# A change to a kernel

A Trainium2 kernel in Tile. Each change is traced through the code before it is run; then its result is given, and at the end why.

## The inputs

From the reference program:

~~~python
kernel_name = 'mk_prb_d1_jaxref_r4_2f3741'
_drawn_inputs = setup_inputs
def setup_inputs(seed: int=0):
    np.random.seed(seed)
    _w = jnp.asarray
    def _L0_attn_setup():
        import jax, jax.numpy as jnp
        import numpy as np
        B, N, C, H = (8, 1024, 256, 16)
        D = C // H
        EPS = 1e-12
        def _l2norm(x):
            n = jnp.sqrt(jnp.sum(x * x, axis=-1, keepdims=True))
            return x / jnp.maximum(n, EPS)
        key = jax.random.key(seed)
        ks = jax.random.split(key, 5)
        return {'x': jax.random.normal(ks[0], (B, N, C), dtype=jnp.float32), 'qkv_w': jax.random.normal(ks[1], (C, 3 * C), dtype=jnp.float32) * 0.02, 'qkv_b': jax.random.normal(ks[2], (3 * C,), dtype=jnp.float32) * 0.02, 'proj_w': jax.random.normal(ks[3], (C, C), dtype=jnp.float32) * 0.02, 'proj_b': jax.random.normal(ks[4], (C,), dtype=jnp.float32) * 0.02}
    _L0_attn_in = _L0_attn_setup()
    def _L0_ffn_setup():
        import jax, jax.numpy as jnp
        import numpy as np
        HIDDEN = 256
        INTER = 1024
        key = jax.random.key(seed)
        k1, k2, k3, k4, k5 = jax.random.split(key, 5)
        hidden_states = jax.random.normal(k1, (4, 512, HIDDEN), dtype=jnp.float32)
        W1 = jax.random.normal(k2, (HIDDEN, INTER), dtype=jnp.float32) * (1.0 / np.sqrt(HIDDEN))
        b1 = jax.random.normal(k3, (INTER,), dtype=jnp.float32) * 0.02
        W2 = jax.random.normal(k4, (INTER, HIDDEN), dtype=jnp.float32) * (1.0 / np.sqrt(INTER))
        b2 = jax.random.normal(k5, (HIDDEN,), dtype=jnp.float32) * 0.02
        return {'hidden_states': hidden_states, 'W1': W1, 'b1': b1, 'W2': W2, 'b2': b2}
    _L0_ffn_in = _L0_ffn_setup()
    _d = {'L0_attn_x': _L0_attn_in['x'], 'L0_attn_qkv_w': _L0_attn_in['qkv_w'], 'L0_attn_qkv_b': _L0_attn_in['qkv_b'], 'L0_attn_proj_w': _L0_attn_in['proj_w'], 'L0_attn_proj_b': _L0_attn_in['proj_b'], 'L0_ffn_W1': _L0_ffn_in['W1'], 'L0_ffn_b1': _L0_ffn_in['b1'], 'L0_ffn_W2': _L0_ffn_in['W2'], 'L0_ffn_b2': _L0_ffn_in['b2']}
    _x0 = _d['L0_attn_x']
    _d['L0_attn_x'] = jax.random.normal(jax.random.fold_in(jax.random.key(seed), 1), (8, 1024, 256), dtype=_x0.dtype)
    del _x0
    return _d
def setup_inputs(seed=0):
    import zlib
    import numpy as np
    out = dict(_drawn_inputs(seed))
    spreads = {}
    factors = {'L0_attn_proj_b': 6.418, 'L0_ffn_b1': 8.0, 'L0_ffn_b2': 6.418}
    for name, (base, spread) in spreads.items():
        noise = np.random.default_rng([zlib.crc32(name.encode()), seed]).standard_normal(out[name].shape)
        drawn = base * np.exp(spread * noise) if base else spread * noise
        out[name] = jnp.asarray(drawn.astype(out[name].dtype))
    for name, factor in factors.items():
        out[name] = (out[name] * factor).astype(out[name].dtype)
    return out
~~~

## The kernel

This version passes the check below.

~~~python
from contextlib import ExitStack
import concourse.bass as bass
import concourse.tile as tile
from concourse import mybir
from concourse.bass import ts
from concourse.masks import make_identity
from concourse._compat import with_exitstack
F32 = mybir.dt.float32
AF = mybir.ActivationFunctionType
ALU = mybir.AluOpType
AX = mybir.AxisListType
@with_exitstack
def kernel_body(
    ctx: ExitStack,
    tc: tile.TileContext,
    x: bass.AP,
    qkv_w: bass.AP,
    qkv_b: bass.AP,
    proj_w: bass.AP,
    proj_b: bass.AP,
    w1: bass.AP,
    b1: bass.AP,
    w2: bass.AP,
    b2: bass.AP,
    out: bass.AP,
):
    nc = tc.nc
    P = 128
    B, N, C = x.shape
    H, D = 16, 16
    assert H * D == C
    INTER = w1.shape[1]
    NT = N // P
    HT = NT // 2
    HN = N // 2
    KC = C // P
    FC = INTER // P
    G = P // D
    S = 32
    R = P // S
    NP, HP = NT // 2, HT // 2
    WARM = 15
    LN_EPS = 1e-5
    L2_EPS = 1e-12
    const = ctx.enter_context(tc.tile_pool(name="const", bufs=1))
    big = ctx.enter_context(tc.tile_pool(name="big", bufs=2))
    one = ctx.enter_context(tc.tile_pool(name="one", bufs=1))
    work = ctx.enter_context(tc.tile_pool(name="work", bufs=2))
    small = ctx.enter_context(tc.tile_pool(name="small", bufs=2))
    psum = ctx.enter_context(tc.tile_pool(name="psum", bufs=7, space=bass.MemoryType.PSUM))
    ps_mix = ctx.enter_context(tc.tile_pool(name="ps_mix", bufs=1, space=bass.MemoryType.PSUM))
    CJ = C // R
    def rows_v(v, b, n):
        return v[b].rearrange("(n p t) c -> n p t c", n=2, p=P)[n]
    def squares_v(v, b, n, j):
        return v[b].rearrange("(n s r t) (j c) -> n j s r t c", n=2, s=S, r=R, j=R)[n, j]
    def bank(shape, name):
        return psum.tile(shape, F32, tag="bank", name=name)
    xs, xqs, xns, xnTs, xSs, hTs, qks, qTs, mixes, Ms, hSs = ({} for _ in range(11))
    def load(b, cuts=(0, HT, NT)):
        if b not in xs:
            xs[b] = xns[b] = one.tile([P, NT, C], F32, tag=f"x{b % 2}", name=f"x_{b}")
        for i, j in zip(cuts, cuts[1:]):
            n = i // HT
            nc.sync.dma_start(
                out=xs[b][:, i:j, :],
                in_=rows_v(x, min(b, B - 1), n)[:, i - n * HT : j - n * HT, :],
            )
    def load_squares(b, halves=(0, 1)):
        xqs[b] = one.tile([P, 2, R, HT, CJ], F32, tag="xq", name=f"xq_{b}")
        for n in halves:
            for j in range(R):
                nc.sync.dma_start(out=xqs[b][ts(j, S), n], in_=squares_v(x, b, n, j))
    ctx.enter_context(tc.manual_schedule())
    wqkv_sb = const.tile([P, KC, 3 * C], F32, tag="wqkv", name="wqkv_sb")
    qkvb_sb = const.tile([P, 3 * C], F32, tag="qkvb", name="qkvb_sb")
    def load_wqkv(cols, queue=nc.sync):
        for k in range(KC):
            queue.dma_start(out=wqkv_sb[:, k, cols], in_=qkv_w[ts(k, P), cols])
    def load_qkvb(cols):
        nc.sync.dma_start(out=qkvb_sb[:, cols], in_=qkv_b[cols].partition_broadcast(P))
    of_qk, of_v = slice(0, 2 * C), slice(2 * C, 3 * C)
    load(0, (0, 1, 2, 4))
    load_qkvb(of_qk)
    load(0, (4, 6, 8))
    b1_rows = one.tile([FC, P], F32, tag="gT", name="b1_rows")
    nc.sync.dma_start(out=b1_rows, in_=b1.rearrange("(k p) -> k p", p=P))
    w1_sb = const.tile([P, KC, INTER], F32, tag="w1", name="w1_sb")
    for k in range(KC):
        nc.sync.dma_start(out=w1_sb[:, k, :], in_=w1[ts(k, P), :])
    load_wqkv(of_v)
    load_qkvb(of_v)
    projw_sb = const.tile([P, KC, C], F32, tag="projw", name="projw_sb")
    w2_sb = const.tile([P, FC, C], F32, tag="w2", name="w2_sb")
    ob = const.tile([P, 3, 2], F32, tag="ob", name="ob")
    def load_halves(dst, w):
        src = w.rearrange("(k p) (j m c) -> m j p k c", p=P, m=2, c=S)
        for m in range(2):
            for j in range(R):
                nc.sync.dma_start(out=dst[:, :, (m * R + j) * S : (m * R + j + 1) * S], in_=src[m, j])
    def load_rest():
        load_halves(projw_sb, proj_w)
        load_halves(w2_sb, w2)
        for i, v in enumerate((proj_b, b2)):
            for j in range(R):
                nc.sync.dma_start(
                    out=ob[ts(j, S), i, :],
                    in_=v.rearrange("(j m c) -> j c m", m=2, c=S)[j],
                )
    mean = one.tile([P, P], F32, tag="Mt", name="mean")
    nc.vector.memset(mean, 1.0 / P)
    ident = const.tile([P, P], F32, tag="ident", name="ident")
    make_identity(nc, ident)
    eps_sb = const.tile([P, 1], F32, tag="eps", name="eps_sb")
    nc.vector.memset(eps_sb, LN_EPS)
    root = const.tile([P, 1], F32, tag="root", name="root")
    nc.scalar.activation(root, eps_sb, AF.Sqrt)
    load_wqkv(of_qk, nc.scalar)
    ones = const.tile([P, 1], F32, tag="ones", name="ones")
    nc.vector.memset(ones, 1.0)
    blk = const.tile([P, G], F32, tag="blk", name="blk")
    nc.vector.tensor_reduce(blk, ident.rearrange("p (g d) -> p g d", d=D), AX.X, ALU.add)
    def sums_of_b(eng, blocks, t):
        b11, b12, b21, b22 = blocks
        for dst, p, q in (
            (t[0], b12, b11), (t[1], b22, t[0]), (b12, b22, b12), (t[2], b21, t[1]),
        ):
            eng.tensor_tensor(dst, p, q, ALU.subtract)
    def sums_of_a(eng, blocks, s1, s2, s4, s3=True):
        a11, a12, a21, a22 = blocks
        eng.tensor_tensor(s1, a21, a22, ALU.add)
        eng.tensor_tensor(s2, s1, a11, ALU.subtract)
        eng.tensor_tensor(s4, a12, s2, ALU.subtract)
        if s3:
            eng.tensor_tensor(a21, a11, a21, ALU.subtract)
    HM, FH, HC = INTER // 2, FC // 2, C // 2
    w1t = const.tile([P, 3, HM], F32, tag="w1t", name="w1t")
    w2t = const.tile([P, 3, FH, HC], F32, tag="w2t", name="w2t")
    def sums_of_w1():
        sums_of_b(
            nc.gpsimd, [w1_sb[:, k, ts(m, HM)] for k in range(2) for m in range(2)],
            [w1t[:, i, :] for i in range(3)],
        )
    def sums_of_w2():
        sums_of_b(
            nc.gpsimd, [w2_sb[:, ts(k, FH), ts(m, HC)] for k in range(2) for m in range(2)],
            [w2t[:, i, :, :] for i in range(3)],
        )
        nc.gpsimd.tensor_tensor(ob[:, 2, :], ob[:, 0, :], ob[:, 1, :], ALU.add)
    def halves(tt):
        return [tt[:, k, ts(n, HP), :, :] for n in range(2) for k in range(2)]
    def sums_of_x(b, part):
        a11, a12, a21, a22 = halves(xnTs[b])
        if part == 0:
            xSs[b] = [
                one.tile([P, HP, P, 2], F32, tag=f"xS{i}", name=f"xS{i}_{b}") for i in (1, 2)
            ]
            s1, s2 = xSs[b]
            nc.gpsimd.tensor_tensor(s1, a21, a22, ALU.add)
            nc.gpsimd.tensor_tensor(s2, s1, a11, ALU.subtract)
            if b > 0:
                s3_of_x(b)
        else:
            s4 = one.tile([P, HP, P, 2], F32, tag="xS4", name=f"xS4_{b}")
            nc.gpsimd.tensor_tensor(s4, a12, xSs[b][1], ALU.subtract)
            xSs[b].append(s4)
    def s3_of_x(b):
        a11, a12, a21, a22 = halves(xnTs[b])
        nc.gpsimd.tensor_tensor(a21, a11, a21, ALU.subtract)
    stats = {}
    def norm_stats(b, tiles):
        for _ in norm_stats_steps(b, tiles):
            pass
    def norm_stats_steps(b, tiles):
        xt, n = xs[b], len(tiles)
        st = work.tile([P, NT, 6], F32, tag="st", name=f"st_{b}_{tiles[0]}")[:, :n, :]
        mv = small.tile([P, NT, 2], F32, tag="mv", name=f"mv_{b}_{tiles[0]}")[:, :n, :]
        for i, t in enumerate(tiles):
            nc.vector.bn_stats(st[:, i, :], xt[:, t, :])
            yield
        for i in range(n):
            nc.vector.bn_aggr(mv[:, i, :], st[:, i, :])
        rstd = small.tile([P, NT], F32, tag="rstd", name=f"rstd_{b}_{tiles[0]}")[:, :n]
        nc.scalar.activation(rstd, mv[:, :, 1], AF.Sqrt, bias=eps_sb)
        for i, t in enumerate(tiles):
            stats[b, t] = i, mv, rstd
        yield
    def norm_scale(b, tiles, on_act):
        i, mv, rstd = stats[b, tiles[0]]
        nc.vector.reciprocal(rstd, rstd)
        if on_act:
            nmr = small.tile([P, NT], F32, tag="nmr", name=f"nmr_{b}_{i}")[:, : len(tiles)]
            nc.vector.scalar_tensor_tensor(nmr, mv[:, :, 0], -1.0, rstd, ALU.mult, ALU.mult)
            for t in tiles:
                stats[b, t] += (nmr,)
    def norm_apply(b, tiles):
        for t in tiles:
            xt, xn = xs[b][:, t, :], xns[b][:, t, :]
            i, mv, rstd, *nmr = stats.pop((b, t))
            if nmr:
                nc.scalar.activation(
                    xn, xt, AF.Identity, bias=nmr[0][:, i : i + 1], scale=rstd[:, i : i + 1]
                )
            else:
                nc.vector.tensor_scalar(
                    xn, xt, mv[:, i, 0:1], rstd[:, i : i + 1], ALU.subtract, ALU.mult
                )
    def turn_on_pe(dst, src, name, halves=(0, 1), copies=(nc.scalar.copy, nc.scalar.copy)):
        for h in halves:
            for kc in range(KC):
                tp = bank([P, HT, P], f"tp{name}_{h}_{kc}")
                for i in range(HT):
                    nc.tensor.transpose(tp[:, i, :], src[:, h * HT + i, ts(kc, P)], ident)
                copies[kc](
                    dst[:, kc, ts(h, HP), :, :].rearrange("p u m w -> p u w m"),
                    tp.rearrange("p (u w) m -> p u w m", w=2),
                )
    def turn(dst, src, name):
        sq = one.tile([P, R, KC, NP, S, 2], F32, tag="turn", name=f"turn_{name}")
        src = src[:, :, 0:C].rearrange("p (u w) (k j s) -> p j k u w s", w=2, k=KC, s=S)
        for j in range(R):
            nc.vector.transpose(sq[:, j, :, :, :, :].rearrange("p k u s w -> p k u w s"), src[:, j])
            for r in range(R):
                nc.sync.dma_start(
                    out=dst[ts(j, S), :, :, ts(r, S), :], in_=sq[ts(r, S), j, :, :, :, :]
                )
            yield
    turns = {}
    def turn_x(b):
        if b not in xnTs:
            xnTs[b] = big.tile([P, KC, NP, P, 2], F32, tag="xnT", name=f"xnT_{b}")
            turns["x", b] = turn(xnTs[b], xns[b], f"x_{b}")
        next(turns["x", b])
    def project(b, within={}, behind={}, held_to=0):
        xnT = xnTs[b]
        if b not in qks:
            qks[b] = one.tile([P, NT, 2 * C], F32, tag="qk", name=f"qk_{b}")
        qk = qks[b]
        late, held = [], []
        for h in range(2):
            ss = small.tile([P, HT, 2 * H], F32, tag="ssk" if h else "ssq", name=f"ss_{b}_{h}", bufs=1)
            for s in range(2):
                norms_of[b, h, s] = ss[:, :, ts(s, H)]
            for i in range(HT):
                t = h * HT + i
                pq = bank([P, 512], f"pq_{b}_{t}")
                for kc in range(KC):
                    nc.tensor.matmul(
                        pq, xnT[:, kc, t // 2, :, t % 2], wqkv_sb[:, kc, 0 : 2 * C],
                        start=(kc == 0), stop=(kc == KC - 1), skip_group_check=True,
                    )
                    if kc == 0:
                        within.get(t, lambda: None)()
                nc.vector.tensor_tensor(qk[:, t, :], pq, qkvb_sb[:, 0 : 2 * C], ALU.add)
                def square(t=t, ss=ss, i=i):
                    sq = work.tile([P, 2 * C], F32, tag="yt", name=f"sq_{b}_{t}")
                    nc.scalar.activation(sq, qk[:, t, :], AF.Square)
                    return lambda: nc.vector.tensor_reduce(
                        ss[:, i, :], sq.rearrange("p (g d) -> p g d", d=D), AX.X, ALU.add
                    )
                held.append(square)
                while held and t >= held_to:
                    late.append(held.pop(0)())
                    while len(late) > 1:
                        late.pop(0)()
                behind.get(t, lambda: None)()
        while late:
            late.pop(0)()
    norms_of = {}
    def invert(ss):
        nc.vector.tensor_scalar_max(ss, ss, L2_EPS * L2_EPS)
        nc.scalar.activation(ss, ss, AF.Sqrt)
        nc.vector.reciprocal(ss, ss)
    def norms_of_first(s):
        parts = [norms_of[0, h, s] for h in range(2)]
        for p in parts:
            nc.vector.tensor_scalar_max(p, p, L2_EPS * L2_EPS)
        yield
        for p in parts:
            nc.scalar.activation(p, p, AF.Sqrt)
        yield
        for p in parts:
            nc.vector.reciprocal(p, p)
        yield
    wt = const.tile([P, 3, C], F32, tag="wt", name="wt")
    dbias = const.tile([P, C], F32, tag="dbias", name="dbias")
    def sums_of_wqk():
        nc.gpsimd.tensor_tensor(dbias, qkvb_sb[:, 0:C], qkvb_sb[:, C : 2 * C], ALU.subtract)
        sums_of_b(
            nc.gpsimd, [wqkv_sb[:, k, ts(m, C)] for k in range(2) for m in range(2)],
            [wt[:, i, :] for i in range(3)],
        )
    def part_of_qk(b, n, g, m):
        return qks[b][:, n * HT + 2 * g : n * HT + 2 * g + 2, ts(m, C)]
    def squares_of(b, n, g, m, ss):
        sq = work.tile([P, 2, C], F32, tag="yt", name=f"sq_{b}_{n}_{g}_{m}")
        nc.scalar.activation(sq, part_of_qk(b, n, g, m), AF.Square)
        return lambda: nc.vector.tensor_reduce(
            ss[:, n * HT + 2 * g : n * HT + 2 * g + 2, :],
            sq.rearrange("p w (g d) -> p w g d", d=D), AX.X, ALU.add,
        )
    def project_by_sums(b):
        xnT, xS = xnTs[b], xSs[b]
        qks[b] = one.tile([P, NT, 2 * C], F32, tag="qk", name=f"qk_{b}")
        ss = small.tile([P, NT, H], F32, tag="ssk", name=f"ssk_{b}", bufs=1)
        a11, a12, s3, a22 = halves(xnT)
        s1, s2, s4 = xS
        b11, t3, b21, b22 = (wqkv_sb[:, k, ts(m, C)] for k in range(2) for m in range(2))
        t1, t2, t4 = (wt[:, i, :] for i in range(3))
        bq, bk = (
            qkvb_sb[:, ts(m, C)].unsqueeze(1).to_broadcast([P, 2, C]) for m in range(2)
        )
        def mm(dst, a, rhs, g, start, stop):
            for w in range(2):
                nc.tensor.matmul(
                    dst[:, w, :], a[:, g, :, w], rhs, start=start and w == 0, stop=stop,
                    skip_group_check=True,
                )
        def add(dst, p, q):
            nc.vector.tensor_tensor(dst, p, q, ALU.add)
            return dst
        def tmp(name, g):
            pool = work if name == "u2" else one
            return pool.tile([P, 2, C], F32, tag=name, name=f"{name}_q_{b}_{g}")
        banks = []
        for g, order in enumerate(("cade", "aedc")):
            banks.append({s: bank([P, 2, C], f"pq{s}_{b}_{g}") for s in order})
        u2s, late = [], []
        for g in range(2):
            a, c_, d, e = (banks[g][s] for s in "acde")
            mm(a, a11, b11, g, True, False)
            u1 = add(tmp("u1", g), a, bk)
            mm(e, s1, t1, g, True, False)
            mm(c_, s2, t2, g, True, True)
            u2 = add(tmp("u2", g), c_, u1)
            u2s.append(u2)
            mm(d, s3, t3, g, True, False)
            u3 = add(tmp("u3", g), d, u2)
            add(part_of_qk(b, 1, g, 1), e, u3)
            while late:
                late.pop(0)()
            late.append(squares_of(b, 1, g, 1, ss))
        for g in range(2):
            a, c_, d, e = (banks[g][s] for s in "acde")
            mm(a, a12, b21, g, False, True)
            add(part_of_qk(b, 0, g, 0), a, bq)
            mm(d, a22, t4, g, False, True)
            add(part_of_qk(b, 1, g, 0), d, u2s[g])
            mm(e, s4, b22, g, False, True)
            add(part_of_qk(b, 0, g, 1), e, u2s[g])
            while late:
                late.pop(0)()
            late.append(squares_of(b, 0, g, 1, ss))
        late.pop(0)()
        q1 = qks[b][:, HT:NT, 0:C]
        nc.gpsimd.tensor_tensor(
            q1, q1, dbias.unsqueeze(1).to_broadcast([P, HT, C]), ALU.add
        )
        invert(ss)
        for h in range(2):
            norms_of[b, h, 1] = ss[:, ts(h, HT), :]
            scale(nc.gpsimd, b, h, 1)
    def norms_of_q(b):
        ss = small.tile([P, NT, H], F32, tag="ssq", name=f"ssq_{b}", bufs=1)
        late = []
        for n in range(2):
            for g in range(2):
                late.append(squares_of(b, n, g, 0, ss))
                if len(late) == 2:
                    late.pop(0)()
        late.pop(0)()
        invert(ss)
        for h in range(2):
            norms_of[b, h, 0] = ss[:, ts(h, HT), :]
    def scale(eng, b, h, s):
        part = qks[b][:, ts(h, HT), ts(s, C)].rearrange("p t (g d) -> p t g d", d=D)
        eng.tensor_tensor(
            part, part,
            norms_of[b, h, s].unsqueeze(3).to_broadcast([P, HT, H, D]), ALU.mult,
        )
    def scale_q(b, h):
        scale(nc.vector, b, h, 0)
    def turn_q(b):
        if b not in qTs:
            qTs[b] = one.tile([P, KC, NP, P, 2], F32, tag="qT", name=f"qT_{b}")
            turns["q", b] = turn(qTs[b], qks[b], f"q_{b}")
        next(turns["q", b])
    def fold_bias_of_v():
        wv = wqkv_sb[:, :, of_v]
        of_rows = bank([P, C], "of_rows")
        nc.tensor.matmul(of_rows, mean, wv[:, 0, :], start=True, stop=True)
        yield
        a = one.tile([P, C], F32, tag="ksum", name="a")
        nc.vector.scalar_tensor_tensor(
            a, qkvb_sb[:, of_v], 1.0 / P, of_rows, ALU.mult, ALU.subtract
        )
        yield
        nc.vector.tensor_tensor(wv, wv, a.unsqueeze(1).to_broadcast([P, KC, C]), ALU.add)
        yield
    def shift(b):
        part = xns[b][:, :, 0:P]
        nc.scalar.activation(part, part, AF.Identity, bias=ones)
    def mix_g(b):
        qk, xn = qks[b], xns[b]
        gp = ps_mix.tile([P, KC, C], F32, tag="mix", name=f"gp_{b}")
        for f in range(KC):
            for t in range(NT):
                nc.tensor.matmul(
                    gp[:, f, :], xn[:, t, ts(f, P)], qk[:, t, C : 2 * C],
                    start=(t == 0), stop=(t == NT - 1),
                )
        gT = one.tile([P, KC, C], F32, tag="gT", name=f"gT_{b}")
        nc.scalar.copy(gT, gp)
        mixes[b] = gT
    gsums = {}
    def blocks_of_xn(b):
        return [xns[b][:, ts(n, HT), ts(f, P)] for f in range(KC) for n in range(2)]
    def blocks_of_kn(b):
        return [
            qks[b][:, ts(n, HT), C + f * P : C + (f + 1) * P] for n in range(2) for f in range(KC)
        ]
    def g_sums(b, part):
        a11, a12, a21, a22 = blocks_of_xn(b)
        b11, b12, b21, b22 = blocks_of_kn(b) if part else [None] * 4
        def tile_of(tag, name):
            return one.tile([P, HT, P], F32, tag=tag, name=f"g{name}_{b}")
        def sub(dst, p, q, op=ALU.subtract):
            nc.gpsimd.tensor_tensor(dst, p, q, op)
        if part == 0:
            s2 = tile_of("gs2", "s2")
            sub(a21, a11, a21)
            sub(s2, a22, a21)
            gsums[b] = [s2]
        elif part == 1:
            gs = one.tile([P, 4, HT, P], F32, tag="turn", name=f"gs_{b}")
            s1, s4, t1, t2 = (gs[:, i] for i in range(4))
            sub(t1, b12, b11)
            sub(s1, gsums[b][0], a11, ALU.add)
            sub(t2, b22, t1)
            sub(b12, b22, b12)
            gsums[b] += [s1, s4, t1, t2]
        else:
            s2, s1, s4, t1, t2 = gsums[b]
            t4 = tile_of("u1", "t4")
            sub(t4, b21, t2)
            sub(s4, a12, s2)
            gsums[b] = [s1, s2, s4, t1, t2, t4]
    def mix_g_by_sums(b):
        a11, a12, s3, a22 = blocks_of_xn(b)
        b11, t3, b21, b22 = blocks_of_kn(b)
        s1, s2, s4, t1, t2, t4 = gsums.pop(b)
        a = ps_mix.tile([P, P], F32, tag="mix", name=f"gpa_{b}")
        c_, d, e = (bank([P, P], f"gp{s}_{b}") for s in "cde")
        us = one.tile([P, 3, P], F32, tag="u3", name=f"u_g_{b}")
        def mm(dst, l, r, start, stop):
            for t in range(HT):
                nc.tensor.matmul(
                    dst, l[:, t, :], r[:, t, :], start=start and t == 0,
                    stop=stop and t == HT - 1, skip_group_check=True,
                )
        def add(dst, p, q):
            nc.vector.tensor_tensor(dst, p, q, ALU.add)
        mm(a, a11, b11, True, False)
        nc.scalar.copy(us[:, 0], a)
        mm(e, s1, t1, True, False)
        mm(c_, s2, t2, True, True)
        add(us[:, 1], c_, us[:, 0])
        mm(d, s3, t3, True, False)
        add(us[:, 2], d, us[:, 1])
        gT = one.tile([P, KC, C], F32, tag="gT", name=f"gT_{b}")
        add(gT[:, 1, P:C], e, us[:, 2])
        mm(a, a12, b21, False, True)
        nc.scalar.copy(gT[:, 0, 0:P], a)
        mm(d, a22, t4, False, True)
        add(gT[:, 1, 0:P], d, us[:, 1])
        mm(e, s4, b22, False, True)
        add(gT[:, 0, P:C], e, us[:, 1])
        mixes[b] = gT
    def mix_kv(b):
        gT = mixes.pop(b)
        kvp = ps_mix.tile([P, KC, P], F32, tag="mix", name=f"kvp_{b}")
        for c in range(KC):
            cols = slice(2 * C + c * P, 2 * C + (c + 1) * P)
            for f in range(KC):
                nc.tensor.matmul(
                    kvp[:, c, :], wqkv_sb[:, f, cols], gT[:, f, ts(c, P)],
                    start=(f == 0), stop=(f == KC - 1),
                )
        kvm = one.tile([P, KC, P], F32, tag="Mt", name=f"kvm_{b}")
        for c in range(KC):
            nc.vector.tensor_tensor(
                kvm[:, c, :].rearrange("p (g d) -> p g d", d=D),
                kvp[:, c, :].rearrange("p (g d) -> p g d", d=D),
                blk.unsqueeze(2).to_broadcast([P, G, D]), ALU.mult,
            )
        mixes[b] = kvm
    def mix_m(b):
        kvm = mixes.pop(b)
        mp = ps_mix.tile([P, KC, C], F32, tag="mix", name=f"mp_{b}")
        for c in range(KC):
            nc.tensor.matmul(mp[:, c, :], kvm[:, c, :], projw_sb[:, c, :], start=True, stop=True)
        M = one.tile([P, KC, C], F32, tag="M", name=f"M_{b}")
        Mt = one.tile([P, 3, HC], F32, tag="Mt", name=f"Mt_{b}")
        Ms[b] = M, Mt
        nc.vector.tensor_copy(M, mp)
        sums_of_b(
            nc.gpsimd, [M[:, k, ts(m, HC)] for k in range(2) for m in range(2)],
            [Mt[:, i, :] for i in range(3)],
        )
    def hidden(b):
        xnT, xS = xnTs[b], xSs[b]
        hT = one.tile([P, FC, NP, P, 2], F32, tag="hT", name=f"hT_{b}")
        hTs[b] = hT
        a11, a12, s3, a22 = halves(xnT)
        s1, s2, s4 = xS
        hSs[b] = hS = one.tile([P, 3, FH + 1, HP, P, 2], F32, tag="hS", name=f"hS_{b}")
        def mm(dst, lhsT, rhs, start, stop):
            nc.tensor.matmul(dst, lhsT, rhs, start=start, stop=stop, skip_group_check=True)
        def block(i, n, m):
            return hT[:, i + m * FH, ts(n, HP), :, :]
        def relu(i, n, m, src):
            fc = i + m * FH
            nc.scalar.activation(
                block(i, n, m), src, AF.Relu, bias=b1_sb[:, fc : fc + 1]
            )
        def add(dst, p, q):
            nc.vector.tensor_tensor(dst, p, q, ALU.add)
            return dst
        def tmp(name):
            pool = work if name[:2] == "u2" else one
            return pool.tile([P, HP, P, 2], F32, tag=name[:2], name=f"{name}_{b}")
        held = {}
        def first(i):
            a, c_, d = (bank([P, HP, P, 2], f"ph{s}_{b}_{i}") for s in "acd")
            lo = ts(i, P)
            mm(a, w1_sb[:, 0, lo], a11, True, False)
            u1 = tmp(f"u1_{i}")
            nc.scalar.copy(u1, a)
            mm(c_, w1t[:, 1, lo], s2, True, True)
            u2 = add(tmp(f"u2_{i}"), c_, u1)
            mm(d, w1_sb[:, 0, HM + i * P : HM + (i + 1) * P], s3, True, False)
            u3 = add(tmp(f"u3_{i}"), d, u2)
            held[i] = [a, d, u2, u3]
        def fifth(i):
            e = bank([P, HP, P, 2], f"phe_{b}_{i}")
            mm(e, w1t[:, 0, ts(i, P)], s1, True, False)
            relu(i, 1, 1, add(block(i, 1, 1), e, held[i].pop()))
            held[i].append(e)
        def last(i):
            a, d, u2, e = held.pop(i)
            lo = ts(i, P)
            mm(a, w1_sb[:, 1, lo], a12, False, True)
            relu(i, 0, 0, a)
            mm(d, w1t[:, 2, lo], a22, False, True)
            relu(i, 1, 0, add(block(i, 1, 0), d, u2))
            mm(e, w1_sb[:, 1, HM + i * P : HM + (i + 1) * P], s4, False, True)
            relu(i, 0, 1, add(block(i, 0, 1), e, u2))
        def sums_of_h(i):
            sums_of_a(
                nc.vector if b == B - 1 and i == FH - 1 else nc.gpsimd,
                [block(i, n, k) for n in range(2) for k in range(2)],
                *(hS[:, s, i] for s in range(3)),
            )
        by_sums = b < B - 1
        small_steps = first_steps(b) if b == 0 else later_steps(b)
        steps = [lambda: first(0), lambda: fifth(0)]
        for i in range(FH):
            if i + 1 < FH:
                steps += [lambda i=i: first(i + 1)]
            steps += [lambda i=i: last(i)]
            if i + 1 < FH:
                steps += [lambda i=i: fifth(i + 1)]
        of_h = {3: (0,), 6: (1,), 9: () if by_sums else (2,), 11: (2, 3) if by_sums else (3,)}
        for n, step in enumerate(steps):
            step()
            if by_sums and n == 10:
                sums_of_x(b + 1, 0)
            if by_sums and n == 11:
                sums_of_x(b + 1, 1)
            for i in of_h.get(n, ()):
                sums_of_h(i)
            for small in small_steps.get(n, ()):
                small()
    def first_steps(b):
        lo, hi, fold = range(HT), range(HT, NT), fold_bias_of_v()
        of_k, of_q = norms_of_first(1), norms_of_first(0)
        return {
            0: [lambda: load_squares(b), lambda: norm_apply(b + 1, lo)],
            1: [lambda: next(of_k)] * 3 + [lambda h=h: scale(nc.gpsimd, b, h, 1) for h in range(2)],
            2: [lambda: shift(b)],
            4: [
                lambda: norm_stats(b + 1, hi), lambda: norm_scale(b + 1, hi, True),
                lambda: norm_apply(b + 1, hi), lambda: next(of_q), lambda: next(of_q),
                lambda: next(of_q), lambda: mix_g(b), lambda: next(fold),
            ] + [lambda: turn_x(b + 1)] * R,
            5: [sums_of_w2, lambda: next(fold), lambda: next(fold)],
            6: [lambda: shift(b + 1), lambda: scale_q(b, 0)],
            7: [lambda: mix_kv(b)],
            8: [lambda: g_sums(b + 1, 0), lambda: scale_q(b, 1)],
            10: [lambda: mix_m(b)],
            11: [lambda: load(b + 2)],
        }
    def later_steps(b):
        return {
            0: [lambda: g_sums(b + 1, 0)] if b + 1 < B else [],
            1: [lambda: mix_kv(b)],
            2: [lambda: scale_q(b, 0)],
            3: [lambda: scale_q(b, 1)],
            4: [lambda: mix_m(b)],
            5: [lambda: turn_q(b)],
            6: [lambda: turn_q(b)],
            7: [lambda: turn_q(b)],
            8: [lambda: turn_q(b)],
            11: [lambda: sums_of_q(b)],
        }
    def sums_of_q(b):
        sums_of_a(
            nc.vector if b == B - 1 else nc.gpsimd,
            halves(qTs[b]), *(hSs[b][:, s, FH] for s in range(3)),
        )
    def product(dst, lhs, rhs, start, stop):
        for n, (l, r) in enumerate(zip(lhs, rhs)):
            nc.tensor.matmul(
                dst, l, r, start=start and n == 0, stop=stop and n == len(lhs) - 1,
                skip_group_check=True,
            )
    def second(b, early=lambda: None, between=lambda: None):
        xq, hT, hS, qT, (M, Mt) = xqs[b], hTs[b], hSs[b], qTs[b], Ms[b]
        a11, a12, s3, a22 = (
            [hT[:, i + k * FH, ts(n, HP), :, :] for i in range(FH)] + [qT[:, k, ts(n, HP), :, :]]
            for n in range(2) for k in range(2)
        )
        s1, s2, s4 = ([hS[:, s, i] for i in range(FH + 1)] for s in range(3))
        b11, t3, b21, b22 = (
            [w2_sb[:, i + k * FH, ts(m, HC)] for i in range(FH)] + [M[:, k, ts(m, HC)]]
            for k in range(2) for m in range(2)
        )
        t1, t2, t4 = ([w2t[:, s, i, :] for i in range(FH)] + [Mt[:, s, :]] for s in range(3))
        def tmp(name):
            pool = work if name in ("u2", "yt") else one
            return pool.tile([P, HP, P, 2], F32, tag=name, name=f"{name}_o_{b}")
        def add(dst, p, q):
            nc.vector.tensor_tensor(dst, p, q, ALU.add)
            return dst
        def turn_back(n, m, y):
            yt = tmp("yt").rearrange("p a b c -> p (a b c)").rearrange(
                "p (u w r c) -> p u w r c", w=2, r=R, c=S
            )
            nc.vector.transpose(
                yt.rearrange("p u w r c -> p u r w c"),
                y.rearrange("p u (s r) w -> p u r w s", r=R),
            )
            xh = xq[:, n, :, :, ts(m, S)].rearrange("p r t c -> p t r c")
            nc.gpsimd.tensor_tensor(xh, xh, yt.rearrange("p u w r c -> p (u w) r c"), ALU.add)
        def join(n, m, bank_, u):
            y = tmp("y")
            nc.vector.scalar_tensor_tensor(y, bank_, ob[:, 2, m : m + 1], u, ALU.add, ALU.add)
            turn_back(n, m, y)
        def store(n):
            for j in range(R):
                nc.sync.dma_start(out=squares_v(out, b, n, j), in_=xq[ts(j, S), n])
        def back_on_pe(m, y, tiles, name):
            tp = bank([P, HT, R, S], f"tp{name}_{b}")
            for t in tiles:
                nc.tensor.transpose(
                    tp[:, t].rearrange("p j c -> p (j c)"), y[:, t // 2, :, t % 2], ident
                )
            xh = xs[B].rearrange("p (n t) (j m c) -> n m p t j c", n=2, m=2, c=S)[1, m]
            at = slice(tiles[0], tiles[-1] + 1)
            nc.vector.tensor_tensor(xh[:, at], xh[:, at], tp[:, at], ALU.add)
        a, c_, d, e = (bank([P, HP, P, 2], f"po{s}_{b}") for s in "acde")
        if b < B - 1:
            parts = [lambda r: r]
        else:
            parts = [lambda r: r[:, 0], lambda r: r[:, 1, :, 0], lambda r: r[:, 1, :, 1]]
        ds = [parts[0](d)] + [
            part(bank([P, HP, P, 2], f"po{s}_{b}")) for s, part in zip("fg", parts[1:])
        ]
        product(a, b11, a11, True, False)
        u1 = tmp("u1")
        nc.scalar.copy(u1, a)
        product(c_, t2, s2, True, True)
        u2 = add(tmp("u2"), c_, u1)
        early()
        u3 = tmp("u3")
        for du, part in zip(ds, parts):
            product(du, t3, [part(r) for r in s3], True, False)
            add(part(u3), du, part(u2))
        between()
        product(e, t1, s1, True, False)
        if b < B - 1:
            join(1, 1, e, u3)
        else:
            y22 = tmp("u1")
            nc.vector.scalar_tensor_tensor(y22, e, ob[:, 2, 1:2], u3, ALU.add, ALU.add)
        yield
        product(a, b21, a12, False, True)
        y = tmp("y")
        nc.scalar.activation(y, a, AF.Identity, bias=ob[:, 2, 0:1])
        turn_back(0, 0, y)
        product(e, b22, s4, False, True)
        join(0, 1, e, u2)
        store(0)
        if b < B - 1:
            product(d, t4, a22, False, True)
            join(1, 0, d, u2)
            store(1)
        else:
            back_on_pe(1, y22, range(HT), "o22")
            y21 = tmp("y")
            def last_store(t, n):
                nc.scalar.dma_start(
                    out=rows_v(out, b, 1)[:, t : t + n, :], in_=xs[B][:, HT + t : HT + t + n, :]
                )
            for k in range(len(ds) + 1):
                if k < len(ds):
                    part = parts[k]
                    product(ds[k], t4, [part(r) for r in a22], False, True)
                    nc.vector.scalar_tensor_tensor(
                        part(y21), ds[k], ob[:, 2, 0:1], part(u2), ALU.add, ALU.add
                    )
                if k == 1:
                    back_on_pe(0, y21, (0, 1), "o21_0")
                    last_store(0, 2)
                elif k > 1:
                    back_on_pe(0, y21, (k,), f"o21_{k}")
                    last_store(k, 1)
        yield
    warm = bank([P, HT, P], "warm")
    nc.tensor.matmul(warm[:, 0, :], mean, mean, start=True, stop=True)
    def keep_warm(n):
        for i in range(n):
            nc.tensor.transpose(warm[:, i % HT, :], ident, ident)
    keep_warm(WARM)
    xnTs[0] = big.tile([P, KC, NP, P, 2], F32, tag="xnT", name="xnT_0")
    def turn_tile(t):
        tp = bank([P, KC, P], f"tpx_{t}")
        for kc in range(KC):
            nc.tensor.transpose(tp[:, kc, :], xns[0][:, t, ts(kc, P)], ident)
        nc.scalar.copy(xnTs[0][:, :, t // 2, :, t % 2], tp)
    def scale_and_apply(t):
        norm_scale(0, (t,), False)
        norm_apply(0, (t,))
    norm_stats(0, (0,))
    scale_and_apply(0)
    turn_tile(0)
    keep_warm(3)
    norm_stats(0, (1,))
    norm_stats(0, (2,))
    scale_and_apply(1)
    norm_stats(0, (3,))
    scale_and_apply(2)
    scale_and_apply(3)
    sums_of_w1()
    b1_sb = const.tile([P, FC], F32, tag="b1", name="b1_sb")
    def tiles_2_3():
        for t in (2, 3):
            turn_tile(t)
        norm_stats(0, (4, 5))
        norm_stats(0, (6, 7))
        norm_scale(0, (4, 5), True)
        norm_scale(0, (6, 7), True)
        norm_apply(0, (4, 5))
        norm_apply(0, (6, 7))
    def tiles_4_to_7():
        for t in range(HT, NT):
            turn_tile(t)
        b1_ps = bank([P, FC], "b1_ps")
        nc.tensor.transpose(b1_ps, b1_rows, ident[:FC, :FC])
        nc.vector.tensor_copy(b1_sb, b1_ps)
        sums_of_x(0, 0)
        sums_of_x(0, 1)
    load(1)
    of_next = norm_stats_steps(1, range(HT))
    project(
        0, {0: lambda: turn_tile(1), 1: tiles_2_3, 3: tiles_4_to_7},
        {t: lambda n=n: [next(of_next) for _ in range(n)] for t, n in ((4, 1), (5, 1), (6, 1), (7, 2))},
        3,
    )
    norm_scale(1, range(HT), True)
    s3_of_x(0)
    sums_of_wqk()
    load_rest()
    for b in range(B):
        if b > 0:
            load_squares(b, (0,) if b == B - 1 else (0, 1))
            if b + 2 < B:
                load(b + 2)
            if b == B - 1:
                load(B, (HT, NT))
        hidden(b)
        if b == 0:
            qTs[0] = one.tile([P, KC, NP, P, 2], F32, tag="qT", name="qT_0")
            turn_on_pe(qTs[0], qks[0], "q_0")
            sums_of_q(0)
        if b + 1 < B:
            project_by_sums(b + 1)
            g_sums(b + 1, 1)
            def early():
                if b + 2 < B:
                    norm_stats(b + 2, range(NT))
                    norm_scale(b + 2, range(NT), True)
            def between():
                g_sums(b + 1, 2)
                norms_of_q(b + 1)
            out_parts = second(b, early, between)
        else:
            out_parts = second(b)
        next(out_parts)
        if b + 1 < B:
            mix_g_by_sums(b + 1)
        if b + 2 < B:
            norm_apply(b + 2, range(NT))
            for _ in range(R):
                turn_x(b + 2)
        next(out_parts)
        if b + 2 < B:
            shift(b + 2)
_INS = [
    "L0_attn_x", "L0_attn_qkv_w", "L0_attn_qkv_b", "L0_attn_proj_w", "L0_attn_proj_b",
    "L0_ffn_W1", "L0_ffn_b1", "L0_ffn_W2", "L0_ffn_b2",
]
_OUTS = [((8, 1024, 256), "float32")]
def kernel(**inputs):
    import numpy as _np
    import concourse.bacc as _bacc
    import concourse.tile as _tile
    from concourse import mybir as _mybir
    from concourse.bass_utils import run_bass_kernel_spmd as _run
    nc = _bacc.Bacc("TRN2", target_bir_lowering=False, num_devices=1)
    arrays, args = {}, []
    for name in _INS:
        a = _np.ascontiguousarray(inputs[name])
        arrays[f"in_{name}_dram"] = a
        args.append(nc.dram_tensor(f"in_{name}_dram", a.shape, _mybir.dt.from_np(a.dtype), kind="ExternalInput").ap())
    for i, (shape, dtype) in enumerate(_OUTS):
        dt = _mybir.dt.from_np(_np.dtype(dtype))
        args.append(nc.dram_tensor(f"out_{i}_dram", shape, dt, kind="ExternalOutput").ap())
    with _tile.TileContext(nc) as tc:
        kernel_body(tc, *args)
    r = _run(nc, [arrays], core_ids=[0])
    got = tuple(r.results[0][f"out_{i}_dram"] for i in range(len(_OUTS)))
    return got[0]
~~~

## The check

Each version is built for the chip and then run in the instruction-level simulator with its race detector on. The run must end, and the outputs must be finite and agree with the reference within bounds. A version can fail by a data race, a semaphore race, a deadlock, NaN or inf, wrong values, a read of memory that it has not written, or a refusal by the build. The simulator fills memory that was never written with NaN and refuses most reads of bytes that still belong to an earlier tile. Tile gives a tile its slot at its first write; tiles of one tag take their slots in the order in which the code first writes them, while other ready work may be reordered; a deadlock over slots is found when the kernel is built.

## Change 1, to the kernel above

~~~diff
--- before.py
+++ after.py
@@ -99,8 +99,8 @@
             for j in range(R):
                 nc.sync.dma_start(out=dst[:, :, (m * R + j) * S : (m * R + j + 1) * S], in_=src[m, j])
     def load_rest():
+        load_halves(w2_sb, w2)
         load_halves(projw_sb, proj_w)
-        load_halves(w2_sb, w2)
         for i, v in enumerate((proj_b, b2)):
             for j in range(R):
                 nc.sync.dma_start(
@@ -146,6 +146,7 @@
             nc.gpsimd, [w2_sb[:, ts(k, FH), ts(m, HC)] for k in range(2) for m in range(2)],
             [w2t[:, i, :, :] for i in range(3)],
         )
+    def sum_of_biases():
         nc.gpsimd.tensor_tensor(ob[:, 2, :], ob[:, 0, :], ob[:, 1, :], ALU.add)
     def halves(tt):
         return [tt[:, k, ts(n, HP), :, :] for n in range(2) for k in range(2)]
@@ -205,16 +206,6 @@
                 nc.vector.tensor_scalar(
                     xn, xt, mv[:, i, 0:1], rstd[:, i : i + 1], ALU.subtract, ALU.mult
                 )
-    def turn_on_pe(dst, src, name, halves=(0, 1), copies=(nc.scalar.copy, nc.scalar.copy)):
-        for h in halves:
-            for kc in range(KC):
-                tp = bank([P, HT, P], f"tp{name}_{h}_{kc}")
-                for i in range(HT):
-                    nc.tensor.transpose(tp[:, i, :], src[:, h * HT + i, ts(kc, P)], ident)
-                copies[kc](
-                    dst[:, kc, ts(h, HP), :, :].rearrange("p u m w -> p u w m"),
-                    tp.rearrange("p (u w) m -> p u w m", w=2),
-                )
     def turn(dst, src, name):
         sq = one.tile([P, R, KC, NP, S, 2], F32, tag="turn", name=f"turn_{name}")
         src = src[:, :, 0:C].rearrange("p (u w) (k j s) -> p j k u w s", w=2, k=KC, s=S)
@@ -236,7 +227,7 @@
         if b not in qks:
             qks[b] = one.tile([P, NT, 2 * C], F32, tag="qk", name=f"qk_{b}")
         qk = qks[b]
-        late, held = [], []
+        late, held, adds = [], [], []
         for h in range(2):
             ss = small.tile([P, HT, 2 * H], F32, tag="ssk" if h else "ssq", name=f"ss_{b}_{h}", bufs=1)
             for s in range(2):
@@ -251,7 +242,13 @@
                     )
                     if kc == 0:
                         within.get(t, lambda: None)()
-                nc.vector.tensor_tensor(qk[:, t, :], pq, qkvb_sb[:, 0 : 2 * C], ALU.add)
+                adds.append(
+                    lambda t=t, pq=pq: nc.vector.tensor_tensor(
+                        qk[:, t, :], pq, qkvb_sb[:, 0 : 2 * C], ALU.add
+                    )
+                )
+                while adds and t > 0:
+                    adds.pop(0)()
                 def square(t=t, ss=ss, i=i):
                     sq = work.tile([P, 2 * C], F32, tag="yt", name=f"sq_{b}_{t}")
                     nc.scalar.activation(sq, qk[:, t, :], AF.Square)
@@ -299,7 +296,7 @@
             ss[:, n * HT + 2 * g : n * HT + 2 * g + 2, :],
             sq.rearrange("p w (g d) -> p w g d", d=D), AX.X, ALU.add,
         )
-    def project_by_sums(b):
+    def project_by_sums(b, within=()):
         xnT, xS = xnTs[b], xSs[b]
         qks[b] = one.tile([P, NT, 2 * C], F32, tag="qk", name=f"qk_{b}")
         ss = small.tile([P, NT, H], F32, tag="ssk", name=f"ssk_{b}", bufs=1)
@@ -330,6 +327,8 @@
             a, c_, d, e = (banks[g][s] for s in "acde")
             mm(a, a11, b11, g, True, False)
             u1 = add(tmp("u1", g), a, bk)
+            for step in within[g : g + 1]:
+                step()
             mm(e, s1, t1, g, True, False)
             mm(c_, s2, t2, g, True, True)
             u2 = add(tmp("u2", g), c_, u1)
@@ -378,8 +377,6 @@
             part, part,
             norms_of[b, h, s].unsqueeze(3).to_broadcast([P, HT, H, D]), ALU.mult,
         )
-    def scale_q(b, h):
-        scale(nc.vector, b, h, 0)
     def turn_q(b):
         if b not in qTs:
             qTs[b] = one.tile([P, KC, NP, P, 2], F32, tag="qT", name=f"qT_{b}")
@@ -593,19 +590,20 @@
                 lambda: norm_apply(b + 1, hi), lambda: next(of_q), lambda: next(of_q),
                 lambda: next(of_q), lambda: mix_g(b), lambda: next(fold),
             ] + [lambda: turn_x(b + 1)] * R,
-            5: [sums_of_w2, lambda: next(fold), lambda: next(fold)],
-            6: [lambda: shift(b + 1), lambda: scale_q(b, 0)],
+            5: [lambda: next(fold), lambda: next(fold), sums_of_wqk, sum_of_biases]
+            + [lambda h=h: scale(nc.gpsimd, b, h, 0) for h in range(2)],
+            6: [lambda: shift(b + 1)],
             7: [lambda: mix_kv(b)],
-            8: [lambda: g_sums(b + 1, 0), lambda: scale_q(b, 1)],
-            10: [lambda: mix_m(b)],
-            11: [lambda: load(b + 2)],
+            8: [lambda: g_sums(b + 1, 0)],
+            10: [lambda: mix_m(b), lambda: turn_q(b)],
+            11: [lambda: turn_q(b), lambda: load(b + 2)],
         }
     def later_steps(b):
         return {
             0: [lambda: g_sums(b + 1, 0)] if b + 1 < B else [],
             1: [lambda: mix_kv(b)],
-            2: [lambda: scale_q(b, 0)],
-            3: [lambda: scale_q(b, 1)],
+            2: [lambda: scale(nc.vector, b, 0, 0)],
+            3: [lambda: scale(nc.vector, b, 1, 0)],
             4: [lambda: mix_m(b)],
             5: [lambda: turn_q(b)],
             6: [lambda: turn_q(b)],
@@ -651,14 +649,16 @@
                 y.rearrange("p u (s r) w -> p u r w s", r=R),
             )
             xh = xq[:, n, :, :, ts(m, S)].rearrange("p r t c -> p t r c")
-            nc.gpsimd.tensor_tensor(xh, xh, yt.rearrange("p u w r c -> p (u w) r c"), ALU.add)
+            eng = nc.vector if b == B - 1 and m == 1 else nc.gpsimd
+            eng.tensor_tensor(xh, xh, yt.rearrange("p u w r c -> p (u w) r c"), ALU.add)
         def join(n, m, bank_, u):
             y = tmp("y")
             nc.vector.scalar_tensor_tensor(y, bank_, ob[:, 2, m : m + 1], u, ALU.add, ALU.add)
             turn_back(n, m, y)
         def store(n):
             for j in range(R):
-                nc.sync.dma_start(out=squares_v(out, b, n, j), in_=xq[ts(j, S), n])
+                queue = nc.scalar if b == B - 1 and j % 2 else nc.sync
+                queue.dma_start(out=squares_v(out, b, n, j), in_=xq[ts(j, S), n])
         def back_on_pe(m, y, tiles, name):
             tp = bank([P, HT, R, S], f"tp{name}_{b}")
             for t in tiles:
@@ -742,12 +742,20 @@
         norm_scale(0, (t,), False)
         norm_apply(0, (t,))
     norm_stats(0, (0,))
-    scale_and_apply(0)
-    turn_tile(0)
-    keep_warm(3)
-    norm_stats(0, (1,))
+    norm_scale(0, (0,), False)
+    i, mv, rstd = stats.pop((0, 0))
+    for kc in range(KC):
+        part = xs[0][:, 0, ts(kc, P)]
+        nc.vector.tensor_scalar(part, part, mv[:, i, 0:1], rstd[:, i : i + 1], ALU.subtract, ALU.mult)
+    norm_stats_1 = norm_stats_steps(0, (1,))
+    for kc in range(KC):
+        tp = bank([P, P], f"tpx_0_{kc}")
+        nc.tensor.transpose(tp, xns[0][:, 0, ts(kc, P)], ident)
+        nc.scalar.copy(xnTs[0][:, kc, 0, :, 0], tp)
+        next(norm_stats_1)
+    keep_warm(2)
+    scale_and_apply(1)
     norm_stats(0, (2,))
-    scale_and_apply(1)
     norm_stats(0, (3,))
     scale_and_apply(2)
     scale_and_apply(3)
@@ -756,12 +764,10 @@
     def tiles_2_3():
         for t in (2, 3):
             turn_tile(t)
-        norm_stats(0, (4, 5))
-        norm_stats(0, (6, 7))
-        norm_scale(0, (4, 5), True)
-        norm_scale(0, (6, 7), True)
-        norm_apply(0, (4, 5))
-        norm_apply(0, (6, 7))
+        for pair in ((4, 5), (6, 7)):
+            norm_stats(0, pair)
+            norm_scale(0, pair, True)
+            norm_apply(0, pair)
     def tiles_4_to_7():
         for t in range(HT, NT):
             turn_tile(t)
@@ -778,9 +784,9 @@
         3,
     )
     norm_scale(1, range(HT), True)
+    load_rest()
     s3_of_x(0)
-    sums_of_wqk()
-    load_rest()
+    sums_of_w2()
     for b in range(B):
         if b > 0:
             load_squares(b, (0,) if b == B - 1 else (0, 1))
@@ -790,11 +796,11 @@
                 load(B, (HT, NT))
         hidden(b)
         if b == 0:
-            qTs[0] = one.tile([P, KC, NP, P, 2], F32, tag="qT", name="qT_0")
-            turn_on_pe(qTs[0], qks[0], "q_0")
+            project_by_sums(1, [lambda: turn_q(0)] * 2)
             sums_of_q(0)
+        elif b + 1 < B:
+            project_by_sums(b + 1)
         if b + 1 < B:
-            project_by_sums(b + 1)
             g_sums(b + 1, 1)
             def early():
                 if b + 2 < B:
~~~

### Trace

1. Hunks in order.
- a. `load_rest`: `w2_sb` is loaded before `projw_sb`.
- b. The `ob[:, 2, :]` add is split out as `sum_of_biases`.
- c. `turn_on_pe` is removed (four `bank` tiles).
- d. `project`: the `qk` add of t=0 is deferred, so `pq_0_0` (tag `bank`) lives longer.
- e. `project_by_sums` gains `within` steps after `u1`.
- f. `scale_q` is inlined.
- g. `first_steps`: `sums_of_wqk`, `sum_of_biases` and the q scaling on GpSimd go to step 5; `turn_q(0)` goes to steps 10 and 11 (tags `qT`, `turn`, `qk`).
- h. `turn_back` engine and `store` queue change for b=7.
- i. Prologue: tile 0 is normed and turned per kc; tags `st`, `mv`, `rstd`, `bank`.
- j. `tiles_2_3` is reordered per pair.
- k. `load_rest`, `s3_of_x(0)` and `sums_of_w2` come before the loop.
- l. `project_by_sums(1, [lambda: turn_q(0)] * 2)` comes before `sums_of_q(0)`.

2. Hunks a, b, k. Is each operand written before it is read? `sums_of_w2` follows `load_rest()`, which fills `w2_sb`. `sum_of_biases` at step 5 reads `ob[:, 0:2]`, also from `load_rest`, and `ob[:, 2]` is first read in `second(0)`. `mix_m` at step 10 reads `projw_sb`, loaded earlier in the trace. All three are covered.

3. `sums_of_wqk` moves to step 5. It overwrites `b12 = wqkv_sb[:, 0, 256:512]`. The raw readers are the matmuls of `project(0)`, traced earlier. The first reader of `wt`, `dbias` and `t3` is `project_by_sums(1)`, after `hidden(0)`. `fold` touches only columns 512:768, which are disjoint.

4. Hunk i. `norm_stats_steps(0, (1,))` yields once after `bn_stats` and once after `stats[b, t]` is set. The loop over KC=2 calls `next` twice, so `stats[0, 1]` exists for `scale_and_apply(1)`. With `bufs=2`, `mv`/`rstd` of tile 0 die at the two `tensor_scalar`s. Tile 1 dies at `scale_and_apply(1)` before tile 3 asks, and tiles 2 and 3 hold two slots together. `stats.pop((0, 0))` has three entries, since `on_act` is False. Each `tp` is [128,128] fp32, 512 B, within one bank. In hunk j each pair is finished before the next starts.

5. Hunk d. At t=0 the add is queued and `square` is held, because `held_to` is 3. At t=1, `while adds and t > 0` issues both adds with `t`, `pq` bound by default arguments. The squares first run at t=3, after the adds. For banks, `warm` ends at `keep_warm(2)`. `pq_0_0`, `pq_0_1` and one or two `tpx` tiles are live, at most 4 of 7, and the `tpx` tiles are freed by ScalarE copies that do not need the adds.

6. q scaling at step 5. `norms_of[0, h, 0]` is finished by three `next(of_q)` calls at step 4. The operands `qks[0]` and `ss` are SBUF, so GpSimd is legal. `turn_q(0)` at step 10 reads the scaled q.

7. Tag `turn`, pool `one`, one slot. `turn_x(1)` runs all R=4 trips at step 4, and its `sq` is released after its DMAs. `turn_q_0` is first written at step 10 and lives through j=3. The next user, `gs_1` in `g_sums(1, 1)`, is traced after `project_by_sums(1)`, so it waits for j=3.

8. The generator `turn(qTs[0], qks[0], "q_0")` is created at step 10, and its body binds `src` to tile `qk_0` at the first `next`. The trips are:
- j=0 at step 10, j=1 at step 11.
- j=2 in `project_by_sums(1)` at g=0, via `within[0:1]`.
- j=3 at g=1, via `within[1:2]`.

Rebinding `qks[1]` does not alter `src`, so the values read are those of `qk_0`.

9. Tag `qk` sits in pool `one`, `bufs=1`: `qks[b] = one.tile([P, NT, 2 * C], F32, tag="qk", ...)`. Tile `qk_1` takes its slot at its first write and needs `qk_0` released, which needs every reader of `qk_0` to be complete. Does the last read of `qk_0` come before the first write of `qk_1`? Trace order on VectorE in the first loop:
- g=0: `u1 = add(tmp("u1", 0), a, bk)`
- g=0: `nc.vector.transpose` j=2, reading `qk_0`
- g=0: `u2`, `u3` adds
- g=0: `add(part_of_qk(b, 1, g, 1), e, u3)`, the first write of `qk_1`
- g=0: `squares_of(1, 1, 0, 1, ss)`, a ScalarE read of `qk_1`
- g=1: `u1` add
- g=1: `nc.vector.transpose` j=3, the last read of `qk_0`

The first write of `qk_1` is traced before the last read of `qk_0`, and both are VectorE instructions.

10. Can a reorder rescue it? The data of transpose j=3 is ready: it needs only `qk_0` and `sq[:, 3]`, and the slot of `sq` is already held. A free scheduler could hoist it ahead of the blocked add. The kernel, however, enters `tc.manual_schedule()` before any instruction and never leaves it inside the body. Its definition is left out. The kernel places its instructions by hand around it (`late`, `held`, `within`), which only has an effect if each engine keeps the traced order. The Trainium skill, "PSUM — Partial Sum Buffer", states that the VectorE queue is strict FIFO. In traced order the add into `qk_1` waits for the release of `qk_0`, the release waits for transpose j=3, and j=3 stands behind that add on the same queue. That is a cycle over the single `qk` slot.

11. Does any printed line break the cycle? `within[g : g + 1]` hands out one step per g, not both at g=0. The steps are placed after `u1`, and g=1's `u1` comes after g=0's write. No `bufs=` override appears on the `qk` tile. Only two `turn_q` calls are in `first_steps`, so j=3 cannot fall earlier. Before the change, `turn_on_pe` and its reads of `qks[0]` were all traced ahead of `project_by_sums(1)`, and that ordering went with the removed block.

12. Remaining places. `sums_of_q(0)` follows j=3, so `qTs[0]` would be full, and `hSs[0][:, s, FH]` is written before `second(0)`. In hunk h, for b=7 `turn_back` with m=1 occurs only in `join(0, 1, e, u2)`: `xh` and `yt` are SBUF, both starting at partition 0, which is legal on VectorE. `store(0)` from the ScalarE queue is a plain fp32 copy, and its tile dependencies on `xq` are tracked. No pool grows.

13. Weighing. Steps 2 to 8 and 12 close with no fault in values, space or legality. Step 9 leaves the first write of `qk_1` ahead of the last read of `qk_0` on one in-order engine with one slot. The one escape is a hoist of transpose j=3 by the scheduler, which the hand-ordered schedule makes unlikely. A slot cycle is found at build, ahead of any fault at run time. The forecast is a deadlock over the `qk` slot.

Verdict before the run: it deadlocks (chance of passing: 17 in 100).

### Result

The version deadlocked.

~~~text
DeadlockException: Deadlock detected!
Tile qk_1_611 (needed by I-640, InstTensorTensor from kernel.py::317) is waiting for a slot of tag 'qk' of pool 'one' (bufs=1); all of that tag's slots are held by qk_0_186.
If the tiles on a line above must be live at the same time, raise bufs= for their tag or give some of them another tag.
  line 845, in kernel: with _tile.TileContext(nc) as tc:
~~~

## Trying a fix

Step 9 found this cycle: `qk_1_611` is the tile whose first write waits for the sole `qk` slot, and `qk_0_186` is the holder that transpose j=3 still reads. I-640, at line 317, is likely the add in `project_by_sums`. Both remaining turns must precede g=0's write.

~~~diff
--- before.py
+++ after.py
@@ -328,5 +328,5 @@
             mm(a, a11, b11, g, True, False)
             u1 = add(tmp("u1", g), a, bk)
-            for step in within[g : g + 1]:
+            for step in within if g == 0 else ():
                 step()
             mm(e, s1, t1, g, True, False)
~~~

Transposes j=2 and j=3 now both follow g=0's `u1` and precede the first write of `qk_1`, so `qk_0` can be released without that write. The `turn` slot is already held by `turn_q_0`, whose four trips stay four, and `gs_1` still comes later. No tile or byte is added. What remains is a fault elsewhere in the large change that this build error hid; the other tags show no such overlap. Chance of passing: 87 in 100.

The patched version passed the check.

The run confirms that the cycle over the slot is gone and that the check finds no second fault behind it; the patched version was not run on a chip, and no other hunk was tested alone. The patch cures the fault: trip j=3 alone changes place, since j=2 was already traced ahead of the write. It gives up the spread of the last two turns over g=0 and g=1. By the same rule the second could stand just before g=0's `add(part_of_qk(b, 1, g, 1), e, u3)`. By the diff's numbering line 317 is the body of `add` in `project_by_sums`, and that helper writes `qk_1` only where its `dst` is a `part_of_qk`.

## Why change 1 failed

With one slot to a tag, a tile's first write waits for the last use of the tile before it, so that use must not stand behind the write on the same in-order queue or wait for the write in any other way. The Trainium skill, "PSUM — Partial Sum Buffer", gives the VectorE queue as strict FIFO. In the original kernel `turn_on_pe` read `qks[0]` wholly before `project_by_sums(1)`. The conflict is over the whole slot: the columns written and read are disjoint.

On a chip. The build stops while the instructions are being ordered, so no program exists and nothing reaches a chip.

The trace in hindsight. Steps 8 and 9 decided it and hold: the trip count and the place of the first write. Step 10 rested on the left-out definition of `tc.manual_schedule()` and guessed that the traced order is kept per engine. The deadlock agrees with that guess, and so does the pass once both turns were traced ahead of the write, though the definition itself stays unseen. Step 10's reason for the guess, that placing by hand "only has an effect if each engine keeps the traced order", is too strong: the traced order also fixes the order in which tiles of one tag are first written. The message names no holding reader. The failing build ran no instruction, so it tested no value of steps 2 to 7 and 12; the patched version ran with those hunks in place and passed, which tests them together and none alone.

To carry over. When a change defers uses of a tile into the routine that first writes a later tile of the same tag, and no other slot of the tag can come free, count the deferred uses and check that none stands behind that write on the same in-order engine or waits for it in another way.
